# Order of the TensorE score matmuls and the row-max matmuls at the start of each attention quad

A Trainium2 kernel in raw Bass, reviewed for correctness before it was run.

## The reference

~~~python
import numpy as np
import jax
import jax.numpy as jnp
def _softmax(x, axis=-1):
    return jax.nn.softmax(x, axis=axis)
def _gelu(x):
    return jax.nn.gelu(x, approximate=True)
def _silu(x):
    return jax.nn.silu(x)
def _sigmoid(x):
    return jax.nn.sigmoid(x)
def _layernorm(x, axis=-1, eps=1e-05):
    m = jnp.mean(x, axis=axis, keepdims=True)
    v = jnp.var(x, axis=axis, keepdims=True)
    return (x - m) / jnp.sqrt(v + eps)
def _scatter_add(tgt, idx, src, axis=0):
    return tgt.at[idx].add(src)
def _segment_sum(src, seg, n):
    return jax.ops.segment_sum(src, seg, n)
kernel_name = 'mk_macaron_d1_jaxref_r8_6863ba'
def setup_inputs(seed: int=0):
    np.random.seed(seed)
    _w = jnp.asarray
    def _L0_attn_setup():
        import jax, jax.numpy as jnp
        import numpy as np
        D_MODEL, H, DK, DV = (128, 16, 64, 64)
        key = jax.random.key(seed)
        ks = jax.random.split(key, 9)
        s = lambda fan_in: 1.0 / np.sqrt(fan_in)
        return {'x': jax.random.normal(ks[0], (2, 256, D_MODEL), dtype=jnp.float32), 'Wq': jax.random.uniform(ks[1], (D_MODEL, H * DK), jnp.float32, -s(D_MODEL), s(D_MODEL)), 'bq': jax.random.uniform(ks[2], (H * DK,), jnp.float32, -s(D_MODEL), s(D_MODEL)), 'Wk': jax.random.uniform(ks[3], (D_MODEL, DK), jnp.float32, -s(D_MODEL), s(D_MODEL)), 'bk': jax.random.uniform(ks[4], (DK,), jnp.float32, -s(D_MODEL), s(D_MODEL)), 'Wv': jax.random.uniform(ks[5], (D_MODEL, DV), jnp.float32, -s(D_MODEL), s(D_MODEL)), 'bv': jax.random.uniform(ks[6], (DV,), jnp.float32, -s(D_MODEL), s(D_MODEL)), 'Wo': jax.random.uniform(ks[7], (H * DV, D_MODEL), jnp.float32, -s(H * DV), s(H * DV)), 'bo': jax.random.uniform(ks[8], (D_MODEL,), jnp.float32, -s(H * DV), s(H * DV))}
    _L0_attn_in = _L0_attn_setup()
    def _L0_ffn_setup():
        import jax, jax.numpy as jnp
        import numpy as np
        K = 2
        key = jax.random.key(seed)
        ks = jax.random.split(key, 9)
        B, S, D, O, E = (4, 128, 128, 128, 8)
        sc = 0.02
        return {'x': jax.random.normal(ks[0], (B, S, D), dtype=jnp.float32), 'gate_w': jax.random.normal(ks[1], (D, E), dtype=jnp.float32) * sc, 'gate_b': jax.random.normal(ks[2], (E,), dtype=jnp.float32) * sc, 'w1': jax.random.normal(ks[3], (E, D, O), dtype=jnp.float32) * sc, 'b1': jax.random.normal(ks[4], (E, O), dtype=jnp.float32) * sc, 'w2': jax.random.normal(ks[5], (E, O, O), dtype=jnp.float32) * sc, 'b2': jax.random.normal(ks[6], (E, O), dtype=jnp.float32) * sc, 'w3': jax.random.normal(ks[7], (E, O, O), dtype=jnp.float32) * sc, 'b3': jax.random.normal(ks[8], (E, O), dtype=jnp.float32) * sc}
    _L0_ffn_in = _L0_ffn_setup()
    _d = {'L0_attn_x': _L0_attn_in['x'], 'L0_attn_Wq': _L0_attn_in['Wq'], 'L0_attn_bq': _L0_attn_in['bq'], 'L0_attn_Wk': _L0_attn_in['Wk'], 'L0_attn_bk': _L0_attn_in['bk'], 'L0_attn_Wv': _L0_attn_in['Wv'], 'L0_attn_bv': _L0_attn_in['bv'], 'L0_attn_Wo': _L0_attn_in['Wo'], 'L0_attn_bo': _L0_attn_in['bo'], 'L0_ffn_gate_w': _L0_ffn_in['gate_w'], 'L0_ffn_gate_b': _L0_ffn_in['gate_b'], 'L0_ffn_w1': _L0_ffn_in['w1'], 'L0_ffn_b1': _L0_ffn_in['b1'], 'L0_ffn_w2': _L0_ffn_in['w2'], 'L0_ffn_b2': _L0_ffn_in['b2'], 'L0_ffn_w3': _L0_ffn_in['w3'], 'L0_ffn_b3': _L0_ffn_in['b3']}
    _x0 = _d['L0_attn_x']
    _d['L0_attn_x'] = jax.random.normal(jax.random.fold_in(jax.random.key(seed), 1), (8, 512, 128), dtype=_x0.dtype)
    del _x0
    return _d
def reference(L0_attn_x, L0_attn_Wq, L0_attn_bq, L0_attn_Wk, L0_attn_bk, L0_attn_Wv, L0_attn_bv, L0_attn_Wo, L0_attn_bo, L0_ffn_gate_w, L0_ffn_gate_b, L0_ffn_w1, L0_ffn_b1, L0_ffn_w2, L0_ffn_b2, L0_ffn_w3, L0_ffn_b3):
    def _L0_attn_ref(x, Wq, bq, Wk, bk, Wv, bv, Wo, bo):
        import jax, jax.numpy as jnp
        import numpy as np
        D_MODEL, H, DK, DV = (128, 16, 64, 64)
        B, S, _ = x.shape
        q = (x @ Wq + bq).reshape(B, S, H, DK)
        k = x @ Wk + bk
        v = x @ Wv + bv
        scores = jnp.einsum('bshd,btd->bhst', q, k) / np.sqrt(DK).astype(x.dtype)
        w = jax.nn.softmax(scores, axis=-1)
        out = jnp.einsum('bhst,btd->bshd', w, v).reshape(B, S, H * DV)
        return out @ Wo + bo
    def _L0_ffn_ref(x, gate_w, gate_b, w1, b1, w2, b2, w3, b3):
        import jax, jax.numpy as jnp
        import numpy as np
        K = 2
        E = gate_w.shape[-1]
        logits = jnp.einsum('bsd,de->bse', x, gate_w) + gate_b
        probs = jax.nn.softmax(logits, axis=1)
        vals, idx = jax.lax.top_k(probs, K)
        h = jax.nn.relu(jnp.einsum('bsd,edo->ebso', x, w1) + b1[:, None, None, :])
        h = jax.nn.relu(jnp.einsum('ebso,eop->ebsp', h, w2) + b2[:, None, None, :])
        y = jax.nn.relu(jnp.einsum('ebso,eop->ebsp', h, w3) + b3[:, None, None, :])
        onehot = jax.nn.one_hot(idx, E, dtype=x.dtype)
        w_tok = jnp.einsum('bske,bsk->bse', onehot, vals)
        ind = onehot.max(axis=2)
        v = jnp.einsum('ebso,bse->eo', y, w_tok)
        out = jnp.einsum('bse,eo->bso', ind, v)
        return out
    x = L0_attn_x
    x = x + 0.5 * _L0_ffn_ref(_layernorm(x, axis=-1), L0_ffn_gate_w, L0_ffn_gate_b, L0_ffn_w1, L0_ffn_b1, L0_ffn_w2, L0_ffn_b2, L0_ffn_w3, L0_ffn_b3)
    x = x + _L0_attn_ref(_layernorm(x, axis=-1), L0_attn_Wq, L0_attn_bq, L0_attn_Wk, L0_attn_bk, L0_attn_Wv, L0_attn_bv, L0_attn_Wo, L0_attn_bo)
    x = x + 0.5 * _L0_ffn_ref(_layernorm(x, axis=-1), L0_ffn_gate_w, L0_ffn_gate_b, L0_ffn_w1, L0_ffn_b1, L0_ffn_w2, L0_ffn_b2, L0_ffn_w3, L0_ffn_b3)
    return x
_drawn_inputs = setup_inputs
def setup_inputs(seed=0):
    import zlib
    import numpy as np
    out = dict(_drawn_inputs(seed))
    spreads = {}
    factors = {'L0_attn_Wq': 4.941,
     'L0_attn_bq': 8.0,
     'L0_attn_Wk': 5.005,
     'L0_attn_bk': 64.0,
     'L0_attn_Wv': 2.986,
     'L0_attn_bo': 9.178,
     'L0_ffn_gate_b': 64.0,
     'L0_ffn_w1': 8.0,
     'L0_ffn_b1': 8.0,
     'L0_ffn_w2': 8.0,
     'L0_ffn_b2': 8.0,
     'L0_ffn_w3': 4.378,
     'L0_attn_bv': 4.343}
    for name, (base, spread) in spreads.items():
        noise = np.random.default_rng([zlib.crc32(name.encode()), seed]).standard_normal(out[name].shape)
        drawn = base * np.exp(spread * noise) if base else spread * noise
        out[name] = jnp.asarray(drawn.astype(out[name].dtype))
    for name, factor in factors.items():
        out[name] = (out[name] * factor).astype(out[name].dtype)
    return out
~~~

## The kernel before

This version passed the check below.

Parts that the change does not touch are left out, as marked.

~~~python
from contextlib import ExitStack
import concourse.bass as bass
from concourse import mybir
F32 = mybir.dt.float32
F32R = mybir.dt.float32r
ALU = mybir.AluOpType
ACT = mybir.ActivationFunctionType
AX = mybir.AxisListType
P = 128
EPS = 1e-5
def wait(engine, semaphore, value):
    if isinstance(value, int) and value <= 0:
        return
    engine.wait_ge(semaphore, value)
def at(start, count=1):
    return slice(start, start + count) if isinstance(start, int) else bass.ds(start, count)
def macaron_kernel(nc, x, Wq, bq, Wk, bk, Wv, bv, Wo, bo, gate_w, gate_b, w1, b1, w2, b2, w3, b3, out):
    B, S, D = x.shape
    E = gate_w.shape[1]
    DK = Wk.shape[1]
    H = Wq.shape[1] // DK
    TPB = S // P
    NT = B * TPB
    NCH = H * DK // P
    SLOT = 32
    GROUPS = B // TPB
    QUADS = H // TPB
    HPQ = H // QUADS
    STEPS = HPQ * TPB
    SCALE = float(DK) ** -0.5
    assert D == P and E == 8 and DK == 64 and TPB == 4 and HPQ == 4
    with ExitStack() as ctx:
        def sb(name, shape, dt=F32):
            return ctx.enter_context(nc.sbuf_tensor(name, shape, dt))
        def bank(name):
            return ctx.enter_context(nc.psum_tensor(name, [P, 512], F32))
        def sem(name):
            return ctx.enter_context(nc.semaphore(name))
# ... lines 39 to 73 left out
        VB = t2[:, 1, :].rearrange("p (j d) -> p j d", j=TPB)
# ... lines 75 to 80 left out
        wd = nc.dram_tensor("wd", [E, B, TPB, P], F32, kind="Internal").ap()
# ... lines 82 to 88 left out
        QA = sb("QA", [P, QUADS, HPQ, S], F32R)
        QB = sb("QB", [P, QUADS, HPQ, S], F32R)
        XA = sb("XA", [P, 2, S], F32R)
        KA = sb("KA", [P, S], F32R)
        KB = sb("KB", [P, S], F32R)
# ... lines 94 to 100 left out
        rzd = nc.dram_tensor("rzd", [2, 2, 2, S], F32, kind="Internal").ap()
        OT = sb("OT_xnT", [P, NCH, S])
        PT = picksT[:, :, :, :].rearrange("p u b t -> p (u b t)").rearrange("p (n s) -> p n s", s=S)
        PD = 4
# ... lines 105 to 111 left out
        OZ = wb1
# ... lines 113 to 149 left out
        F = [ffn_sems(0), ffn_sems(1)]
# ... lines 151 to 202 left out
        LAG = 3
        def side_steps(i, n, has_prev, has_next):
            todo = []
            if i or has_prev:
                if n == 6:
                    todo.append(("reciprocals", None))
            if i < 2 or has_next:
                qb, qi = (0, i + 2) if i < 2 else (1, i - 2)
                for ch, steps in ((0, (3, 4, 5, 6, 7)), (1, (7, 8, 9, 10, 15) if i == 1 else (8, 9, 10, 11, 15))):
# ... lines 212 to 217 left out
                    if n == steps[4]:
                        todo.append(("q_copy", (qb, qi, ch)))
            if i == 1 and has_next:
                todo += {7: [("x_normal", None)], 9: [("x_turn", None)], 10: [("x_turned", None)], 11: [("x_low", None)],
                         12: [("k", None)], 13: [("k_high", None)], 14: [("k_low", None)]}.get(n, [])
            if i == 2 and has_next:
                todo += {0: [("v", None)], 1: [("v_bias", None)]}.get(n, [])
            if i < QUADS - 1 or has_next:
                for k in range(STEPS):
                    if k * 13 // STEPS == n:
                        todo.append(("max", k))
                if n == 13:
                    todo.append(("max_row", None))
            if (i or has_prev) and n in (13, 14):
                todo.append(("scale", n - 13))
            if has_prev and i == 1:
# ... lines 234 to 256 left out
        PARTS = [slice(0, NT // 2), slice(NT // 2, NT), slice(0, TPB), slice(TPB, NT), slice(0, NT - TPB), slice(NT - TPB, NT)]
# ... lines 258 to 263 left out
        def _(sp):
# ... lines 265 to 323 left out
            def attention():
                sp.wait_ge(s_wl, 4)
                sp.dma_start(wos[:, :, :], Wo.rearrange("(c p) n -> p c n", p=P)).then_inc(s_wo, 16)
                place_max_row(0, 0)
                def body(b, has_prev, has_next):
                    for i in range(QUADS):
                        if i:
# ... lines 331 to 333 left out
                        if i + 1 < QUADS:
                            place_max_row(b, i + 1)
                        elif has_next:
                            place_max_row(b + 1, 0)
                bodies(sp, body)
# ... lines 339 to 347 left out
        def _(pool):
# ... lines 349 to 357 left out
            def exp_low(b, i, n):
                N = STEPS * (QUADS * b + i) + n
# ... lines 360 to 405 left out
            def attention():
# ... lines 407 to 411 left out
                for i in range(2):
                    for ch in range(2):
                        q_copy(0, i, ch)
                def body(b, has_prev, has_next):
                    for i in range(QUADS):
                        for n in range(STEPS):
                            if n % TPB != TPB - 1:
                                exp_low(b, i, n)
                            for stage, arg in side_steps(i, n, has_prev, has_next):
                                if stage == "q_copy":
                                    q_copy(b + arg[0], *arg[1:])
# ... lines 423 to 434 left out
        def _(pe):
# ... lines 436 to 454 left out
            def gate(f):
# ... lines 456 to 470 left out
                for stage, arg in gate_steps(f):
                    if stage == "turn":
                        if f == 1 and arg == 0:
                            pe.wait_ge(s_oz, H * B)
                        turn_x(arg)
                        if pending is not None:
                            logits(pending)
                        pending = arg
                    elif pending is not None and stage in ("bias", "weights", "stats", "reciprocals"):
                        logits(pending)
                        pending = None
                    if stage == "probs":
                        pe.wait_ge(s["probs_ready"], arg + 1)
                        if f == 1 and arg == 1:
                            pe.wait_ge(s_x1d, X1_ALL)
                        for j in range(TPB):
                            mm = pe.transpose(psX[arg][:, P * j:P * (j + 1)], prs[:, arg, P * j:P * (j + 1)], ident[:, :])
                        mm.then_inc(s["probs_transposed"], 1)
                    elif stage == "picks":
                        pe.wait_ge(s["picked"], arg + 1)
                        if arg == 1:
                            pe.wait_ge(s["relu2_done"], 2)
                        elif f == 0:
                            pe.wait_ge(s_bc, 1)
                        for src, bank in ((indp, psX[arg]), (wp, psP[arg])):
                            for q in range(TPB):
                                b = TPB * arg + q
                                mm = pe.transpose(bank[:, P * q:P * (q + 1)],
                                                  src[:, TPB * b:TPB * (b + 1), :].rearrange("p t e -> p (t e)"), ident[:, :])
                            mm.then_inc(s["picks_transposed"], 1)
                    elif stage == "layer1":
                        if arg == 0:
                            pe.wait_ge(s["x_low"], 1)
                            if f == 0:
                                pe.wait_ge(s_wl, 1)
                        if arg < 2:
                            pe.wait_ge(s["xnT_ready"], B - 1 + arg)
                        layer1(s, arg, arg, 0)
                    elif stage == "layer2":
                        if f == 0:
                            pe.wait_ge(s_wl, 2)
                        if arg == 0:
                            pe.wait_ge(s["wT_ready"], 1)
                        layer2(s, arg, arg)
                    elif stage == "end_weigh":
                        for n in range(STEPS - LAG, STEPS):
                            weigh(B - 1, QUADS - 1, n)
                    elif stage == "out":
                        for k in arg:
                            out_proj(B - 1, k)
                    elif stage == "y_back":
                        y_back(B - 1)
                pe.wait_ge(s["indT_ready"], 1)
                pe.matmul(psX[0][:, 0:NT * E], ones[:, :], wtok[:, :, :].rearrange("p t e -> p (t e)"), start=True, stop=True
                          ).then_inc(s["picks_transposed"], 1)
            def experts(f):
                s = F[f]
                if f == 0:
                    pe.wait_ge(s_wl, 3)
                pe.wait_ge(s["x_low"], B)
                pe.wait_ge(s["wT_ready"], GROUPS)
                def body(b, has_next):
                    for e in range(E):
                        m = E * b + e
                        if e + 4 < E or has_next:
                            layer1(s, (e + 4) % E, m + 4, b if e + 4 < E else b + 1)
                        if e + 2 < E or has_next:
                            layer2(s, (e + 2) % E, m + 2)
                        layer3(s, e, m)
                body(0, True)
                with pe.Fori(1, B - 1) as b:
                    body(b, True)
                body(B - 1, False)
            def update(f):
                s = F[f]
                pe.wait_ge(s["v_ready"], 1)
                pe.wait_ge(s["wsum_done"], 1)
                pe.transpose(psX[0][:, 0:P], vrep[:, :, :].rearrange("p j e -> p (j e)"), ident[:, :]).then_inc(s["v_transposed"], 1)
                pe.wait_ge(s["VB_ready"], 1)
                for b in range(B - 3 if f == 0 else B):
                    apply_update(f, b)
            def apply_update(f, b):
                s = F[f]
                bank = update_banks[b % len(update_banks)]
                if f == 0 and b >= len(update_banks):
                    pe.wait_ge(s["x_updated"], 1)
                    wait(pe, s_uc, b - len(update_banks))
                elif f == 1:
                    wait(pe, s["x_updated"], b + 1 - len(update_banks))
                pe.matmul(bank[:, :], indT[:, b, :], VB.rearrange("p j d -> p (j d)"), start=True, stop=True
                          ).then_inc(s["update_done"], 1)
            def x_turn(b):
                pe.wait_ge(s_axn, b + 1)
                wait(pe, s_x1d, x1_of_xt(b))
                for j in range(TPB):
                    mm = pe.transpose(X1[:, P * j:P * (j + 1)], xn[:, 0, j, :], ident[:, :])
                mm.then_inc(s_x1f, 1)
            def k_proj(b):
                wait(pe, s_x1d, x1_of_xt(b) + 1)
                wait(pe, s_x0d, x0_of_k(b))
                pe.matmul(X0[:, :], wks[:, :], xaT, start=True, stop=True).then_inc(s_x0f, 1)
            def v_proj(b):
                bank = x0_bank(x0_of_v(b))
                if bank is X0:
                    wait(pe, s_x0d, x0_of_v(b))
                for j in range(TPB):
                    mm = pe.matmul(bank[:, DK * j:DK * (j + 1)], xaT[:, P * j:P * (j + 1)], wvs[:, :], start=True, stop=True)
                mm.then_inc(s_x0f, 1)
            def q_proj(b, i, ch):
                c = 2 * i + ch
                bank = x0_bank(x0_of_q(b, i, ch))
                if bank is X0:
                    wait(pe, s_x0d, x0_of_q(b, i, ch))
                if ch == 0:
                    pe.wait_ge(s_xal, b + 1)
                cols = slice(P * c, P * (c + 1))
                pe.matmul(bank[:, :], wqhi[:, cols], XA[:, 0, :], start=True, stop=False)
                pe.matmul(bank[:, :], wqhi[:, cols], XA[:, 1, :], start=False, stop=False)
                pe.matmul(bank[:, :], wqlo[:, cols], XA[:, 0, :], start=False, stop=True).then_inc(s_x0f, 1)
            def scores_for_max(b, i, k):
                g = QUADS * b + i
                if k in (0, STEPS // 2):
                    wait(pe, s_x0d, x0_of_q(b, i, 2 * k // STEPS) + 1)
                if k == 0:
                    if i == 0:
                        pe.wait_ge(s_khi, b + 1)
                wait(pe, s_max, STEPS * g + k - 1)
                h, j = k // TPB, k % TPB
                pe.matmul(psS[k % 2][:, :], QA[:, i, h, P * j:P * (j + 1)], (KAn if i == 0 else KA)[:, :], start=True, stop=True
                          ).then_inc(s_s, 1)
            def turn_max(b, i):
                pe.wait_ge(s_max, STEPS * (QUADS * b + i + 1))
                wait(pe, s_x1d, x1_of_mt(b, i))
                pe.transpose(X1[0:STEPS, 0:P], mx[:, i % 2, :], ident[:, :]).then_inc(s_x1f, 1)
            def scores(b, i, n):
                g = QUADS * b + i
                N = STEPS * g + n
                h, t = n // TPB, n % TPB
                if n == 0:
                    pe.wait_ge(s_mrow, 16 * (g + 1))
                    pe.wait_ge(s_qdup, 2 * (g + 1))
                    if i == 0:
                        pe.wait_ge(s_ksw, b + 1)
                wait(pe, s_exp, N - 1)
                ps = psP[n % 2][:, :]
                pe.matmul(ps, KA[:, P * t:P * (t + 1)], QA[:, i, h, :], start=True, stop=False)
                pe.matmul(ps, KB[:, P * t:P * (t + 1)], QB[:, i, h, :], start=False, stop=True).then_inc(s_st, 1)
            def weigh(b, i, n):
                N = STEPS * (QUADS * b + i) + n
                h, t = n // TPB, n % TPB
                if t == 0:
                    wait(pe, s_oz, HPQ * (QUADS * b + i) + h - 1)
                if n == 0 and i == 0:
                    pe.wait_ge(s_vsw, b + 1)
                    if isinstance(b, int) and b == 0:
                        pe.wait_ge(s_x0d, X0_START)
                if t == TPB - 1:
                    wait(pe, s_lod, HPQ * (QUADS * b + i) + h + 1)
                else:
                    wait(pe, s_lop, (TPB - 1) * (HPQ * (QUADS * b + i) + h) + t + 1)
                vh, vl = (v[:, t, h % 2:h % 2 + 2, :].rearrange("p u d -> p (u d)") for v in (Vh, Vl))
                ps = psO[h % 2][:, :]
                pe.matmul(ps, vh, Ph[:, n % PD, :], start=(t == 0), stop=False)
                pe.matmul(ps, vl, Ph[:, n % PD, :], start=False, stop=False)
                pe.matmul(ps, vh, Pl[:, n % PD, :], start=False, stop=(t == TPB - 1)).then_inc(s_pv, 1)
            def out_proj(b, k):
                if k == 0:
                    wait(pe, s_x1d, x1_of_op(b))
                    pe.wait_ge(s_wo, 16)
                pe.wait_ge(s_sc, QUADS * b + k + 1)
                for c in (2 * k, 2 * k + 1):
                    mm = pe.matmul(X1[:, :], wos[:, c, :], OT[:, c, :], start=(c == 0), stop=(c == NCH - 1))
                if c == NCH - 1:
                    mm.then_inc(s_x1f, 1)
            def y_back(b):
                wait(pe, s_x1d, x1_of_yt(b))
                for j in range(TPB):
                    mm = pe.transpose(X1[:, P * j:P * (j + 1)], yT[:, P * j:P * (j + 1)], ident[:, :])
                mm.then_inc(s_x1f, 1)
            def attention():
                pe.wait_ge(s_wa, 16 * 4)
                x_turn(0)
                apply_update(0, B - 3)
                apply_update(0, B - 2)
                k_proj(0)
                apply_update(0, B - 1)
                pe.wait_ge(s_wl, 4)
                q_proj(0, 0, 0)
                pe.wait_ge(s_uc, B - 1)
                q_proj(0, 0, 1)
                for k in range(STEPS):
                    scores_for_max(0, 0, k)
                    if k == 1:
                        q_proj(0, 1, 0)
                    elif k == 3:
                        v_proj(0)
                    elif k == 5:
                        q_proj(0, 1, 1)
                turn_max(0, 0)
                def body(b, has_prev, has_next):
                    for i in range(QUADS):
                        for n in range(STEPS):
                            late = before(b, i, n, LAG) if n >= LAG or i or has_prev else None
                            if late and n == 0:
                                weigh(*late)
                            scores(b, i, n)
                            if n and ("max_row", None) in side_steps(i, n - 1, has_prev, has_next):
                                turn_max(*((b, i + 1) if i + 1 < QUADS else (b + 1, 0)))
                            for stage, arg in side_steps(i, n, has_prev, has_next):
                                nb, ni = (b, i + 1) if i + 1 < QUADS else (b + 1, 0)
                                if stage == "out":
                                    out_proj(b - 1, arg)
                                elif stage == "y_back":
                                    y_back(b - 1)
                                elif stage == "q":
                                    q_proj(b + arg[0], arg[1], arg[2])
                                elif stage == "x_turn":
                                    x_turn(b + 1)
                                elif stage == "k":
                                    k_proj(b + 1)
                                elif stage == "v":
                                    v_proj(b + 1)
                                elif stage == "max":
                                    scores_for_max(nb, ni, arg)
                            if late and n:
                                weigh(*late)
                bodies(pe, body)
            gate(0)
            experts(0)
            update(0)
            attention()
            gate(1)
            experts(1)
            update(1)
        @block.scalar
        def _(act):
            def relu1(s, e, m):
                act.wait_ge(s["l1_done"], m + 1)
                wait(act, s["h1_ready"], m - 1)
                act.activation(t1[:, e % 2, :], psS[e % 2][:, :], ACT.Relu, bias=bcol[:, R_B1 + e:R_B1 + e + 1]
                               ).then_inc(s["relu1_done"], 1)
            def relu2(s, e, m):
                act.wait_ge(s["l2_done"], m + 1)
                wait(act, s["h2_ready"], m - 1)
                act.activation(t2[:, e % 2, :], psP[e % 2][:, :], ACT.Relu, bias=bcol[:, R_B2 + e:R_B2 + e + 1]
                               ).then_inc(s["relu2_done"], 1)
                wait(act, s["l3_done"], m - 1)
                act.wait_ge(s["relu2_done"], m + 1)
                act.copy(h2h[:, e % 2, :], t2[:, e % 2, :]).then_inc(s["h2_high"], 1)
            def wq_high():
                act.copy(wqhi[:, :], wraw[3]).then_inc(s_wh, 1)
            def root(k):
                act.wait_ge(s_var, k + 1)
                act.activation(std[:, PARTS[k]], var[:, PARTS[k]], ACT.Sqrt).then_inc(s_std, 1)
            def gate(f):
                s = F[f]
                for stage, arg in gate_steps(f):
                    if stage == "turn":
                        act.wait_ge(s["xn_transposed"], arg + 1)
                        if f == 1:
                            wait(act, s["x_low"], arg - PD + 1)
                            wait(act, s["logits_done"], arg - PD + 1)
                        act.copy(xh[:, arg, :], psS[arg % 2][:, :])
                        act.copy(xnT(f, arg), psS[arg % 2][:, :]).then_inc(s["xnT_ready"], 1)
                    elif stage == "picks":
                        if f == 0:
                            act.wait_ge(s_wl, 2)
                        else:
                            act.wait_ge(s["x_low"], B - 1 + arg)
                        act.wait_ge(s["picks_transposed"], 2 * arg + 2)
                        act.copy(wT[:, TPB * arg:TPB * (arg + 1), :].rearrange("p b t -> p (b t)"), psP[arg][:, :]
                                 ).then_inc(s["wT_ready"], 1)
                    elif stage == "layer1":
                        if arg == 0:
                            act.wait_ge(s["xn_transposed"], B)
                        relu1(s, arg, arg)
                    elif stage == "layer2":
                        if f == 0 and arg == 0:
                            act.wait_ge(s_wl, 3)
                        relu2(s, arg, arg)
                    elif stage == "root":
                        root(arg)
                        if f == 0 and arg == 0:
                            act.wait_ge(s_bt, 1)
                            act.copy(bcol[:, :], psP[0][:, 0:ROWS]).then_inc(s_bc, 1)
                    elif stage == "exp":
                        act.wait_ge(s["logits_biased"], arg + 1)
                        act.activation(prs[:, arg, :], lgs, ACT.Exp, bias=gst[:, arg, 0:1], accum_out=gst[:, arg, 1:2]
                                       ).then_inc(s["gate_exp"], 1)
                    elif stage == "end_head":
                        take_head(B - 1, QUADS - 1, HPQ - 1)
                    elif stage == "y_bias":
                        y_bias(B - 1)
            def experts(f):
                s = F[f]
                def body(b, has_next):
                    for e in range(E):
                        m = E * b + e
                        if e + 4 < E or has_next:
                            relu1(s, (e + 4) % E, m + 4)
                        if e + 2 < E or has_next:
                            relu2(s, (e + 2) % E, m + 2)
                body(0, True)
                with act.Fori(1, B - 1) as b:
                    body(b, True)
                body(B - 1, False)
            def x_turned(b):
                wait(act, s_x1f, x1_of_xt(b) + 1)
                if not (isinstance(b, int) and b == 0):
                    act.wait_ge(s_x0f, x0_of_q(b - 1, QUADS - 1, 1) + 1)
                act.copy(XA[:, 0, :], X1[:, :])
                act.copy(xaT, X1[:, :]).then_inc(s_x1d, 1)
            def k_high(b):
                wait(act, s_x0f, x0_of_k(b) + 1)
                wait(act, s_ksw, b)
                if not (isinstance(b, int) and b == 0):
                    act.wait_ge(s_s, STEPS * (QUADS * (b - 1) + 1))
                act.activation(KAn[:, :], X0[:, :], ACT.Identity, bias=bcol[:, R_BK:R_BK + 1]).then_inc(s_khi, 1)
            def q_high(b, i, ch):
                c = 2 * i + ch
                wait(act, s_x0f, x0_of_q(b, i, ch) + 1)
                wait(act, s_st, STEPS * (QUADS * b + i - QUADS + 1))
                bank = x0_bank(x0_of_q(b, i, ch))
                for r in range(2):
                    ins = act.activation(QA[0:DK, i, 2 * ch + r, :], bank[DK * r:DK * (r + 1), :], ACT.Identity,
                                         bias=bcol[DK * r:DK * (r + 1), R_BQ + c:R_BQ + c + 1])
                ins.then_inc(s_qhi, 1)
            def exponent(b, i, n):
                N = STEPS * (QUADS * b + i) + n
                act.wait_ge(s_st, N + 1)
                wait(act, s_pv, N - PD + 1)
                act.activation(PT[:, n % PD, :], psP[n % 2][:, :], ACT.Exp, scale=SCALE)
                act.activation(Ph[:, n % PD, :], psP[n % 2][:, :], ACT.Exp, scale=SCALE).then_inc(s_exp, 1)
            def take_head(b, i, h):
                act.wait_ge(s_pv, TPB * (H * b + HPQ * i + h + 1))
                wait(act, s_sc, QUADS * b + i - 1)
                act.copy(OZ[:, HPQ * (i % 2) + h, :], psO[h % 2][:, :]).then_inc(s_oz, 1)
            def y_bias(b):
                wait(act, s_x1f, x1_of_op(b) + 1)
                act.activation(yT, X1[:, :], ACT.Identity, bias=bcol[:, R_BO:R_BO + 1]).then_inc(s_x1d, 1)
            def copy_update(b):
                act.wait_ge(F[0]["update_done"], b + 1)
                act.copy(wb1[:, b - 1, :], update_banks[b % len(update_banks)][:, :]).then_inc(s_uc, 1)
            def attention():
                copy_update(1)
                root(2)
                for b in range(2, B - 3):
                    copy_update(b)
                x_turned(0)
                copy_update(B - 3)
                copy_update(B - 2)
                k_high(0)
                copy_update(B - 1)
                for i in range(2):
                    for ch in range(2):
                        q_high(0, i, ch)
                root(3)
                def body(b, has_prev, has_next):
                    for i in range(QUADS):
                        for n in range(STEPS):
                            exponent(b, i, n)
                            for stage, arg in side_steps(i, n, has_prev, has_next):
                                if stage == "q_high":
                                    q_high(b + arg[0], *arg[1:])
                                elif stage == "x_turned":
                                    x_turned(b + 1)
                                elif stage == "k_high":
                                    k_high(b + 1)
                                elif stage == "y_bias":
                                    y_bias(b - 1)
                            if n % TPB == LAG and (n > LAG or i or has_prev):
                                hb, hi, hn = before(b, i, n, LAG + 1)
                                take_head(hb, hi, hn // TPB)
                bodies(act, body)
            gate(0)
            experts(0)
            wq_high()
            attention()
            gate(1)
            experts(1)
        @block.vector
        def _(dve):
            for t in (gws, gbc, vrep):
                dve.memset(t[tuple(slice(None) for _ in t.shape)], 0.0)
            dve.memset(ones[:, :], 1.0)
            for e in range(E):
                dve.memset(prio[:, e:e + 1], float(E - e))
            dve.memset(lgs, 0.0)
            dve.memset(prs[0:1, 0, :], -1.0).then_inc(s_zero, 1)
            dve.wait_ge(s_zero, 1)
            dve.tensor_copy(Vh[:, :, 1, :], ones[:, 0:DK].unsqueeze(1).to_broadcast([P, TPB, DK]))
            dve.tensor_copy(Vl[:, :, 1, :], lgs[:, 0:DK].unsqueeze(1).to_broadcast([P, TPB, DK]))
            dve.tensor_copy(KB[DK:P, :], lgs[DK:P, :]).then_inc(s_zero, 1)
            dve.wait_ge(s_zero, 2)
            dve.tensor_copy(KB[DK:DK + 1, :], prs[0:1, 0, :]).then_inc(s_zero, 1)
            ln_count = [0]
            def ln_link(ins):
                ln_count[0] += 1
                ins.then_inc(s_ln, 1)
                dve.wait_ge(s_ln, ln_count[0])
            def tile_stats(b):
                for j in range(TPB):
                    ins = dve.bn_stats(stats[:, at(TPB * b + j), :].rearrange("p o k -> p (o k)"),
                                       xs[:, at(TPB * b + j), :].rearrange("p o d -> p (o d)"))
                return ins
            def moments(k):
                t = PARTS[k]
                ln_link(dve.tensor_tensor(mean[:, t], stats[:, t, 1], stats[:, t, 4], ALU.add))
                ln_link(dve.tensor_tensor(mdif[:, t], stats[:, t, 1], stats[:, t, 4], ALU.subtract))
                ln_link(dve.tensor_tensor(var[:, t], stats[:, t, 2], stats[:, t, 5], ALU.add))
                ln_link(dve.tensor_tensor(sq[:, t], mdif[:, t], mdif[:, t], ALU.mult))
                ln_link(dve.tensor_scalar(var[:, t], var[:, t], 1.0 / D, EPS, ALU.mult, ALU.add))
                ln_link(dve.tensor_scalar(mean[:, t], mean[:, t], 0.5, None, ALU.mult))
                dve.scalar_tensor_tensor(out=var[:, t], in0=sq[:, t], scalar=0.25, in1=var[:, t], op0=ALU.mult, op1=ALU.add
                                         ).then_inc(s_var, 1)
            def split1(s, e, m):
                dve.wait_ge(s["relu1_done"], m + 1)
                wait(dve, s["l2_done"], m - 1)
                dve.tensor_copy(h1h[:, e % 2, :], t1[:, e % 2, :]).then_inc(s["h1_high"], 1)
                dve.wait_ge(s["h1_high"], m + 1)
                dve.tensor_tensor(h1l[:, e % 2, :], t1[:, e % 2, :], h1h[:, e % 2, :].bitcast(F32), ALU.subtract
                                  ).then_inc(s["h1_ready"], 1)
            def invert(k):
                dve.wait_ge(s_std, k + 1)
                ln_link(dve.reciprocal(rstd[:, PARTS[k]], std[:, PARTS[k]]))
            def gate(f):
# ... lines 897 to 944 left out
                for stage, arg in gate_steps(f):
# ... lines 946 to 951 left out
                    elif stage == "moments":
                        if f == 0 or arg == 5:
                            ins.then_inc(s_stats, 1)
                            dve.wait_ge(s_stats, {0: 1, 1: 2, 5: 5}[arg])
# ... lines 956 to 992 left out
            def experts(f):
# ... lines 994 to 1000 left out
                def body(b, slot, last):
                    for e in range(E):
                        if e + 4 < E or not last:
                            split1(s, (e + 4) % E, E * b + e + 4)
                        if isinstance(b, int) and b == 0:
# ... lines 1006 to 1101 left out
            def scale(b, i, par):
                g = QUADS * b + i
                slot = HPQ * (i % 2)
                if par == 0:
                    wait(dve, s_rzb, 32 * (g + 1))
                    if i == 0 and not (isinstance(b, int) and b == 0):
                        dve.wait_ge(s_x1f, x1_of_op(b - 1) + 1)
                rows = slice(DK * par, DK * (par + 1))
# ... lines 1110 to 1117 left out
            def attention():
# ... lines 1119 to 1155 left out
                switch_values(0)
                def body(b, has_prev, has_next):
                    for i in range(QUADS):
                        for n in range(STEPS):
                            if n % TPB == 0 and (n or i or has_prev):
                                exp_low(*before(b, i, n, 1))
                            if i == 0 and n == LAG and has_prev:
                                switch_values(b)
                            for stage, arg in side_steps(i, n, has_prev, has_next):
                                nb, ni = (b, i + 1) if i + 1 < QUADS else (b + 1, 0)
                                pb, pi = (b, i - 1) if i else (b - 1, QUADS - 1)
# ... lines 1167 to 1182 left out
                                elif stage == "max_row":
                                    max_turned(nb, ni)
                                    if i == 1 and has_prev:
                                        tile_stats(b - 1)
                    if has_next:
                        switch_keys(b + 1)
                bodies(dve, body)
# ... lines 1190 to 1196 left out
_INS = ["L0_attn_x", "L0_attn_Wq", "L0_attn_bq", "L0_attn_Wk", "L0_attn_bk", "L0_attn_Wv", "L0_attn_bv", "L0_attn_Wo",
        "L0_attn_bo", "L0_ffn_gate_w", "L0_ffn_gate_b", "L0_ffn_w1", "L0_ffn_b1", "L0_ffn_w2", "L0_ffn_b2", "L0_ffn_w3",
        "L0_ffn_b3"]
def kernel(**inputs):
# ... lines 1201 to 1206 left out
    for name in _INS:
        a = _np.ascontiguousarray(inputs[name])
        arrays[f"in_{name}"] = a
        args.append(nc.dram_tensor(f"in_{name}", a.shape, _mybir.dt.from_np(a.dtype), kind="ExternalInput").ap())
    shape = inputs["L0_attn_x"].shape
    args.append(nc.dram_tensor("out_0", shape, _mybir.dt.float32, kind="ExternalOutput").ap())
# ... lines 1213 to 1216 left out
~~~

## The change

At the first step of a quad, `scores` has to wait for the row of maxima that is placed by DMA (`s_mrow`) and for the duplicated queries (`s_qdup`). The change lets TensorE first issue the row-max matmuls of the next quad, which depend on neither, so that the in-order queue does useful work during the round trip. The scores of step 0 follow that work. In the last quad of the last batch, which has no next quad, a fallback issues them after the side steps.

~~~diff
--- before.py
+++ after.py
@@ -672,9 +672,10 @@
                         for n in range(STEPS):
                             late = before(b, i, n, LAG) if n >= LAG or i or has_prev else None
                             if late and n == 0:
                                 weigh(*late)
-                            scores(b, i, n)
+                            if n:
+                                scores(b, i, n)
                             if n and ("max_row", None) in side_steps(i, n - 1, has_prev, has_next):
                                 turn_max(*((b, i + 1) if i + 1 < QUADS else (b + 1, 0)))
                             for stage, arg in side_steps(i, n, has_prev, has_next):
                                 nb, ni = (b, i + 1) if i + 1 < QUADS else (b + 1, 0)
@@ -691,8 +692,12 @@
                                 elif stage == "v":
                                     v_proj(b + 1)
                                 elif stage == "max":
                                     scores_for_max(nb, ni, arg)
+                                    if n == 0:
+                                        scores(b, i, n)
+                            if n == 0 and not (i < QUADS - 1 or has_next):
+                                scores(b, i, n)
                             if late and n:
                                 weigh(*late)
                 bodies(pe, body)
             gate(0)
~~~

## The check

The check is the build for the chip, then a run in the instruction-level simulator with its race detector on. The run must end, and the outputs must be finite and agree with the reference within bounds. The ways it can end:

A. it passes
B. a data race: two accesses to the same memory (SBUF, PSUM or DRAM) that nothing orders, a PSUM bank conflict among them
C. a semaphore race: a wait that different increments can meet, or an increment or clear that is not ordered with a wait and can change what the wait sees
D. deadlock or hang: instructions wait on each other for ever, whether the build finds the cycle, the simulator stops, or the run times out
E. NaN or inf turns up in an output or on the way
F. wrong values: finite, but they differ from the reference by more than the check allows
G. a read of memory that was never written or still holds another tile's data, or an access out of bounds
H. the build refuses the kernel: no space, an operand or instruction that the hardware rules do not allow, or a check of the builder such as low-precision accumulation
I. the chip stops the program with an error

## The review, before the run

**Waits moved past one another.**
- `scores_for_max(nb, ni, 0)` now precedes `scores(b, i, 0)`, so it must not depend on this quad's step 0.
- Its `s_x0d` wait is for queries projected one quad or more earlier: quad `i` projects `i + 2`, or `i - 2` of the next batch.
- `s_khi` for batch b+1 comes from quad 1, step 13, and is needed in quad 3.
- For k = 0 and k = 1, `wait(pe, s_max, STEPS * g + k - 1)` needs at most 16 maxima per earlier quad. `turn_max` already waited for those on the same engine.
- No cycle appears here, and psS[0] and psS[1] are free.

**Coverage of step 0.**
- Quads with a next quad reach the call inside the `max` branch.
- The last quad of batch B-1 has no `max` stages, and `not (i < QUADS - 1 or has_next)` catches exactly that one.
- No quad is left without its step 0.

**How often the call runs.** This place deserves the least trust. The new call sits inside the `elif stage == "max"` branch, so it runs once per `max` entry at n = 0.
- The entries come from `if k * 13 // STEPS == n`, with STEPS = HPQ * TPB = 16.
- k = 0 gives 0, k = 1 gives 13 // 16 = 0, and k = 2 gives 26 // 16 = 1.
- Sixteen maxima are spread over thirteen steps, and step 0 holds two of them.
- The TensorE order at n = 0 is therefore: max 0, scores(b,i,0), max 1, scores(b,i,0) again.

**First consequence, bank psP[0].**
- The first `scores` raises `s_st` to 1. That releases `act.wait_ge(s_st, N + 1)` in `exponent(0, 0, 0)`, which reads `psP[0]` in two ACTIVATEs.
- The second `scores(0, 0, 0)` restarts the group in the same bank with `start=True`. Its only guard on the bank is `wait(pe, s_exp, N - 1)`.
- For N = 0 that wait is -1 and is skipped. For later N it asks only for the exponent of step N-2, the previous user of the bank.
- Nothing orders the second write after ScalarE's read of the first result. Only one row-max matmul stands between them, so the two overlap in time.
- The Trainium skill's PSUM page says that a TensorE write and a ScalarE access to one bank and quadrant at once is a collision. Equal values do not excuse it.

**Second consequence, bank psP[1].**
- `s_st` is 2 after the duplicate. `exponent(0, 0, 1)` waits for 2, so it may read `psP[1]` before `scores(0, 0, 1)` has written it.
- `scores(0, 0, 1)` waits for `s_exp` ≥ 0, which is no wait at all. This is a second unordered pair.
- Each quad except the final one adds another increment, 31 extra over 8 × 4 quads, so `s_st` stops matching the step number.

**Other failure kinds.**
- Every increment of `s_st` comes from TensorE in program order, so the excess is deterministic rather than a semaphore race.
- All waits are `wait_ge`, so an excess releases consumers early and does not block anyone.
- `psP` was written in earlier phases, so an early read finds stale data, not unwritten memory.
- Stale scores would also give wrong softmax weights, but the race detector should stop at the first overlapping access.
- Shapes, dtypes and operands are unchanged, so the build has nothing new to refuse.

**Checked and safe.**
- `weigh` keeps its order relative to `scores`: before it at n = 0, after it at n > 0.
- The `Ph`/`Pl` rotation is still guarded by `s_pv` and by the `s_lop`/`s_lod` waits.
- `turn_max` runs only for n > 0, so it does not meet the moved call.

Chances: A 2%, B 89%, C 2%, D 2%, E 1%, F 2%, G 1%, H 0.5%, I 0.5%.

Forecast: B

## The result

The version failed with a data race.

~~~text
PsumBankConflict: PSUM bank conflict (core 0): Activation READ(psP0) and the earlier PE WRITE(psP0) both use PSUM bank 2, partitions 0-31, and nothing orders them: the earlier instruction is PE instruction #694 and engine Activation is only synchronized with PE instructions through #692. Two engines may not access one 2048-byte PSUM bank within the same 32-partition quadrant at the same time, reads included and whether or not their bytes overlap (here partitions 0-127 on PE and 0-127 on Activation): the bank is one single-ported RAM per partition and the hardware does not arbitrate. On trn2 the NEFF runs to completion and NRT reports TRAINIUM_NC_ERROR_TYPE_PSUM_COLLISION (NRT_EXEC_COMPLETED_WITH_ERR, code 1004), a colliding read can return corrupted data and a colliding Activation or DVE write is mostly dropped; measured for every pairing of a PE write, an Activation read or write and a DVE read or write in one block, clean across quadrants and across banks. Order the two with a semaphore wait, or put them on different banks. (neuron-cc's scheduler fences such pairs, in a pass concourse does not run; Tile serializes the accesses to each PSUM bank.)
Prior Instruction I-1630 :  PE Matmult wait:S[keys_switched]>=1 out=[dt.float32@psP0_set:[[512, 128], [1, 512]]] in=[dt.float32r@QA_set:[[8192, 128], [1, 512]], dt.float32r@KA_set:[[512, 128], [1, 128]]] start_tensor_calc=True stop_tensor_calc=False tile_size=(128, 128) tile_position=(0, 0) 
Current Instruction I-4936 : ACT Activation wait:S[scoresT_done]>=1 out=[dt.float32@picksT_set:[[2048, 128], [1, 512]]] in=[dt.float32@psP0_set:[[512, 128], [1, 512]], 0, 0.125, 0] func=ActivationFunctionType.Exp 
~~~

## The repair

A later version passed the same check. Against the failing version:

~~~diff
--- before.py
+++ after.py
@@ -588,18 +588,20 @@
                 pe.matmul(bank[:, :], wqhi[:, cols], XA[:, 1, :], start=False, stop=False)
                 pe.matmul(bank[:, :], wqlo[:, cols], XA[:, 0, :], start=False, stop=True).then_inc(s_x0f, 1)
             def scores_for_max(b, i, k):
                 g = QUADS * b + i
                 if k in (0, STEPS // 2):
                     wait(pe, s_x0d, x0_of_q(b, i, 2 * k // STEPS) + 1)
                 if k == 0:
                     if i == 0:
                         pe.wait_ge(s_khi, b + 1)
+                    elif i == 1:
+                        pe.wait_ge(s_ksw, b + 1)
                 wait(pe, s_max, STEPS * g + k - 1)
                 h, j = k // TPB, k % TPB
                 pe.matmul(psS[k % 2][:, :], QA[:, i, h, P * j:P * (j + 1)], (KAn if i == 0 else KA)[:, :], start=True, stop=True
                           ).then_inc(s_s, 1)
             def turn_max(b, i):
                 pe.wait_ge(s_max, STEPS * (QUADS * b + i + 1))
                 wait(pe, s_x1d, x1_of_mt(b, i))
                 pe.transpose(X1[0:STEPS, 0:P], mx[:, i % 2, :], ident[:, :]).then_inc(s_x1f, 1)
             def scores(b, i, n):
@@ -687,19 +689,19 @@
                                     q_proj(b + arg[0], arg[1], arg[2])
                                 elif stage == "x_turn":
                                     x_turn(b + 1)
                                 elif stage == "k":
                                     k_proj(b + 1)
                                 elif stage == "v":
                                     v_proj(b + 1)
                                 elif stage == "max":
                                     scores_for_max(nb, ni, arg)
-                                    if n == 0:
+                                    if n == 0 and arg == 0:
                                         scores(b, i, n)
                             if n == 0 and not (i < QUADS - 1 or has_next):
                                 scores(b, i, n)
                             if late and n:
                                 weigh(*late)
                 bodies(pe, body)
             gate(0)
             experts(0)
             update(0)
~~~

## Which parts matter

Each of these was run through the same check:

- only the part of the repair at lines 597 to 597 (from `wait(pe, s_max, STEPS * g + k - 1)`) of the failing version: failed with a data race, as before
- only the part of the repair at lines 696 to 696 (from `if n == 0:`) of the failing version: failed with a data race ("RaceCondition: Single-core race (core 0) / READ(KA) without proper synchronization with prior op WRITE(KA) which is DVE instruction #550, but this READ is only synchronized with DVE instructions through #546. / Prior Instruction I-7583 : DVE TensorCopy wait:S[x0_drained]>=11 out=[dt.float32r@KA_set:[[512, 128], [1, 512]]] in=[dt.float32r@KAn_set:[[512, 128], [1, 512]]] ")

## Why

**The duplicated call.** The new `scores(b, i, n)` sits under `elif stage == "max":` with the guard `if n == 0:`, so it runs once for every `max` entry of step 0. The entries come from `if k * 13 // STEPS == n` with STEPS = 16. Both k = 0 (0 // 16 = 0) and k = 1 (13 // 16 = 0) fall on step 0, while k = 2 gives 26 // 16 = 1. TensorE therefore issues max 0, scores, max 1, scores again.

**How the message arises.** The Activation instruction waits for `scoresT_done` ≥ 1, reads psP0, applies Exp with scale 0.125 and writes `picksT`, of which `PT` is a view. That is the first ACTIVATE of `exponent(0, 0, 0)`, whose wait is `s_st` ≥ N + 1 = 1.

The first `scores(0, 0, 0)` raises `s_st` on its second matmul, so the wait covers that whole call. The reported PE write into psP0 lies beyond what the wait covers, so it belongs to the repeated call. Its operands, `QA` and 128 columns of `KA`, fit the first matmul of `scores`. The numbers fit too: #692 as the increment, #693 as the row-max matmul, #694 as the repeat, provided that only matmuls are counted there.

The repeat's own guard on the bank, `wait(pe, s_exp, N - 1)`, has value -1 and emits nothing. Nothing holds the write back from ScalarE's read.

**The lost order on `KA`.** `scores_for_max` reads `(KAn if i == 0 else KA)`. For quad 1 that is `KA`, yet the function had no wait on `s_ksw`. The version before relied on `scores(b, 0, 0)`, earlier in TensorE's order, which waits with `pe.wait_ge(s_ksw, b + 1)`.

The change puts quad 1's first row-max matmul ahead of that wait. Its own `s_max` wait covers all but the last of quad 0's maxima, and the earlier `turn_max` waited for all of them, but DVE calls `switch_keys(b + 1)` after the step loops, and so after the next batch's maxima for quad 0. The maxima therefore do not order the write of `KA` before the read.

**What each part of the repair does.** `if n == 0 and arg == 0:` leaves one scores call per quad. That removes the repeated write and the extra `s_st` increments. With this part alone the run failed on READ(KA) against a DVE TensorCopy from KAn to KA.

`elif i == 1: pe.wait_ge(s_ksw, b + 1)` restores the order for `KA`. With this part alone the run failed on a data race as before, because the repeat was still there. Both parts are needed. Both are cures: one deletes the stray write and its increments, the other adds a real semaphore wait on the producer. The fallback for the last quad has no part in either race.

**Not settled.** The `KA` message does not name the batch in words, but its wait `x0_drained` ≥ 11 is the one of `switch_keys(1)`, so it came from batch 1. No run shows the conflict on psP[1] that one extra `s_st` increment would allow, nor whether the output values would have been wrong.

## On a chip

The psP0 conflict would do harm on a chip wherever the two accesses overlap in time: the Trainium skill's page "PSUM — Partial Sum Buffer" says that a TensorE write and a ScalarE read on one bank and quadrant at once raise an error status, and that the reader mostly gets wrong data. By the code, the surplus `s_st` increments would also let ScalarE run ahead of the scores, and quad 1's row-max matmul could read `KA` before its new keys arrive.

## The review in hindsight

The forecast and the cause of the reported conflict were right. The deciding step was evaluating `if k * 13 // STEPS == n` for k = 0 and k = 1, which showed that the moved call runs twice at step 0. Checking that `wait(pe, s_exp, N - 1)` emits nothing for N = 0 then showed that nothing guards the bank.

There is a real flaw in the first section. It says that `scores_for_max(nb, ni, 0)` "must not depend on this quad's step 0", then goes through the waits the function contains, `s_x0d`, `s_khi` and `s_max`, and calls the psS banks free. It did not go through the operands that the matmul reads. `(KAn if i == 0 else KA)` reads `KA` for quad 1, and in the TensorE code as printed `s_ksw` is waited on only in `scores`, at `n == 0` with `i == 0`: the very call being moved. The position of `switch_keys(b + 1)` after DVE's step loops shows that `s_max` does not stand in for it. A repair of the duplicate alone would have failed again, as the run of that part did.

## What to carry to other kernels

When a call is moved into a loop over scheduled work, count how many entries the schedule yields at that step; a second pass repeats both the writes and the semaphore increments. When an instruction moves behind another on the same engine, list the waits it carried and check every operand of the work now ahead of it, because that work may have relied on those waits without having its own. After the first reported race, look for a second: here each half of the repair alone still failed.
